# Last batch's normalise-and-rotate tail spread over VectorE, ScalarE and GpSimd, with the start-up loads redistributed between two DMA queues

A Trainium2 kernel in raw Bass, reviewed for correctness before it was run.

## The reference

~~~python
import numpy as np
import jax
import jax.numpy as jnp
def _softmax(x, axis=-1):
    return jax.nn.softmax(x, axis=axis)
def _gelu(x):
    return jax.nn.gelu(x, approximate=True)
def _silu(x):
    return jax.nn.silu(x)
def _sigmoid(x):
    return jax.nn.sigmoid(x)
def _layernorm(x, axis=-1, eps=1e-05):
    m = jnp.mean(x, axis=axis, keepdims=True)
    v = jnp.var(x, axis=axis, keepdims=True)
    return (x - m) / jnp.sqrt(v + eps)
def _scatter_add(tgt, idx, src, axis=0):
    return tgt.at[idx].add(src)
def _segment_sum(src, seg, n):
    return jax.ops.segment_sum(src, seg, n)
kernel_name = 'mk_cond_seq_d2_seqx_r2_f8fa6f'
def setup_inputs(seed: int=0):
    np.random.seed(seed)
    _w = jnp.asarray
    def _rec_inputs():
        import jax
        import jax.numpy as jnp
        _rk = jax.random.key(seed)
        x = -0.0002928 + 1 * jax.random.normal(jax.random.fold_in(_rk, 1), (8, 512, 512), jnp.float32)
        _lenS = 512 - jax.random.randint(jax.random.fold_in(_rk, 7), (8,), 0, max(1, 512 // 4) + 1, jnp.int32)
        _lenS2 = 512 - jax.random.randint(jax.random.fold_in(_rk, 8), (8,), 0, max(1, 512 // 4) + 1, jnp.int32)
        itok_B_0_7 = jax.random.randint(jax.random.fold_in(_rk, 11), (8,), 0, 8, jnp.int32)
        condB_theta = jax.random.uniform(jax.random.fold_in(_rk, 12), (8,), jnp.float32, 0.0, 0.983423)
        condB_phi = jax.random.uniform(jax.random.fold_in(_rk, 13), (8,), jnp.float32, 0.0, 0.961312)
        return (x, itok_B_0_7, condB_theta, condB_phi)
    x, itok_B_0_7, condB_theta, condB_phi = _rec_inputs()
    def _L0_cond_setup():
        import jax, jax.numpy as jnp
        import numpy as np
        E, H, I = (8, 512, 2048)
        B, S = (4, 512)
        LN_EPS = 1e-12
        key = jax.random.key(seed)
        ks = jax.random.split(key, 8)
        x = jax.random.normal(ks[0], (B, S, H), dtype=jnp.float32)
        expert_idx = jax.random.randint(ks[1], (B,), 0, E, dtype=jnp.int64)
        Wi = jax.random.normal(ks[2], (E, H, I), dtype=jnp.float32) * 0.02
        bi = jnp.zeros((E, I), dtype=jnp.float32)
        Wo = jax.random.normal(ks[3], (E, I, H), dtype=jnp.float32) * 0.02
        bo = jnp.zeros((E, H), dtype=jnp.float32)
        gamma = jnp.ones((E, H), dtype=jnp.float32)
        beta = jnp.zeros((E, H), dtype=jnp.float32)
        return {'input_tensor': x, 'expert_idx': expert_idx, 'Wi': Wi, 'bi': bi, 'Wo': Wo, 'bo': bo, 'gamma': gamma, 'beta': beta}
    _L0_cond_all = _L0_cond_setup()
    _L0_cond_in = {k: v for k, v in _L0_cond_all.items() if k in ('Wi', 'bi', 'Wo', 'bo', 'gamma', 'beta')}
    del _L0_cond_all
    def _L1_cond_setup():
        import jax, jax.numpy as jnp
        import numpy as np
        key = jax.random.key(seed)
        k1, k2, k3 = jax.random.split(key, 3)
        B, N, D = (16, 2048, 512)
        embeddings = jax.random.normal(k1, (B, N, D), dtype=jnp.float32)
        theta = jax.random.uniform(k2, (B,), dtype=jnp.float32)
        phi = jax.random.uniform(k3, (B,), dtype=jnp.float32)
        return {'embeddings': embeddings, 'theta': theta, 'phi': phi}
    _L1_cond_all = _L1_cond_setup()
    _L1_cond_in = {k: v for k, v in _L1_cond_all.items() if k in ()}
    del _L1_cond_all
    return {'x': x, 'itok_B_0_7': itok_B_0_7, 'condB_theta': condB_theta, 'condB_phi': condB_phi, 'L0_cond_Wi': _L0_cond_in['Wi'], 'L0_cond_bi': _L0_cond_in['bi'], 'L0_cond_Wo': _L0_cond_in['Wo'], 'L0_cond_bo': _L0_cond_in['bo'], 'L0_cond_gamma': _L0_cond_in['gamma'], 'L0_cond_beta': _L0_cond_in['beta']}
def reference(x, itok_B_0_7, condB_theta, condB_phi, L0_cond_Wi, L0_cond_bi, L0_cond_Wo, L0_cond_bo, L0_cond_gamma, L0_cond_beta):
    import jax
    import jax.numpy as jnp
    def _L0_cond_ref(input_tensor, expert_idx, Wi, bi, Wo, bo, gamma, beta):
        import jax, jax.numpy as jnp
        import numpy as np
        E, H, I = (8, 512, 2048)
        B, S = (4, 512)
        LN_EPS = 1e-12
        Wi_b = Wi[expert_idx]
        bi_b = bi[expert_idx]
        Wo_b = Wo[expert_idx]
        bo_b = bo[expert_idx]
        g_b = gamma[expert_idx]
        be_b = beta[expert_idx]
        h = jax.nn.gelu(jnp.einsum('bsh,bhi->bsi', input_tensor, Wi_b) + bi_b[:, None, :], approximate=False)
        o = jnp.einsum('bsi,bih->bsh', h, Wo_b) + bo_b[:, None, :]
        r = o + input_tensor
        mu = jnp.mean(r, axis=-1, keepdims=True)
        var = jnp.mean(jnp.square(r - mu), axis=-1, keepdims=True)
        y = (r - mu) * jax.lax.rsqrt(var + LN_EPS)
        return y * g_b[:, None, :] + be_b[:, None, :]
    def _L1_cond_ref(embeddings, theta, phi):
        import jax, jax.numpy as jnp
        import numpy as np
        B, N, D = embeddings.shape
        e = embeddings.reshape(B, N, D // 4, 4)
        ct = jnp.cos(theta)[:, None, None]
        st = jnp.sin(theta)[:, None, None]
        cp = jnp.cos(phi)[:, None, None]
        sp = jnp.sin(phi)[:, None, None]
        x0, x1, x2, x3 = (e[..., 0], e[..., 1], e[..., 2], e[..., 3])
        out = jnp.stack([x0 * ct + x1 * st, -x0 * st + x1 * ct, x2 * cp + x3 * sp, -x2 * sp + x3 * cp], axis=-1)
        return out.reshape(B, N, D)
    x = _L0_cond_ref(x, itok_B_0_7, L0_cond_Wi, L0_cond_bi, L0_cond_Wo, L0_cond_bo, L0_cond_gamma, L0_cond_beta)
    x = _L1_cond_ref(x, condB_theta, condB_phi)
    return x
_drawn_inputs = setup_inputs
def setup_inputs(seed=0):
    import zlib
    import numpy as np
    out = dict(_drawn_inputs(seed))
    spreads = {'L0_cond_bi': (0.0, 0.1),
     'L0_cond_bo': (0.0, 0.1),
     'L0_cond_gamma': (1.0, 0.2),
     'L0_cond_beta': (0.0, 0.1)}
    factors = {}
    for name, (base, spread) in spreads.items():
        noise = np.random.default_rng([zlib.crc32(name.encode()), seed]).standard_normal(out[name].shape)
        drawn = base * np.exp(spread * noise) if base else spread * noise
        out[name] = jnp.asarray(drawn.astype(out[name].dtype))
    for name, factor in factors.items():
        out[name] = (out[name] * factor).astype(out[name].dtype)
    return out
~~~

## The kernel before

This version passed the check below.

~~~python
from contextlib import ExitStack
import numpy as np
import concourse.bass as bass
from concourse import mybir
F32 = mybir.dt.float32
F32R = mybir.dt.float32r
I32 = mybir.dt.int32
ALU = mybir.AluOpType
ACT = mybir.ActivationFunctionType
P = 128
LN_EPS = 1e-12
RING = 4
LAG = 2
def build(nc, xT, x_rows, experts, angles, weights, biases, params, out):
    BATCHES, _, KC, S = xT.shape
    E, TILES, _, TILE_W = weights.shape
    SB = x_rows.shape[2]
    H = x_rows.shape[3]
    WI = KC * P
    EARLY = TILES - LAG
    GROUPS = TILES // RING
    assert TILE_W == WI + H and GROUPS * RING == TILES and H == S == 512
    with ExitStack() as ctx:
        def sb(name, shape, dt):
            return ctx.enter_context(nc.sbuf_tensor(name, shape, dt))
        def sem(name):
            return ctx.enter_context(nc.semaphore(name))
        x_raw = sb("x_raw", [P, KC, S], F32)
        x_high = sb("x_high", [P, KC, S], F32R)
        x_low = sb("x_low", [P, KC, S], F32R)
        x_residual = sb("x_residual", [P, SB, H], F32)
        param = sb("param", [P, 3, H], F32)
        w_raw = sb("w_raw", [P, RING, TILE_W], F32)
        w_high = sb("w_high", [P, RING, TILE_W], F32R)
        w_low = sb("w_low", [P, RING, TILE_W], F32R)
        hidden = sb("hidden", [P, RING, S], F32)
        h_high = sb("h_high", [P, RING, S], F32R)
        h_low = sb("h_low", [P, RING, S], F32R)
        rows = sb("rows", [P, SB, H], F32)
        direct = sb("direct", [P, H], F32)
        crossed = sb("crossed", [P, H], F32)
        result = sb("result", [P, SB, H], F32)
        stats = sb("stats", [P, nc.vector.BN_STATS_DIM], F32)
        moments = sb("moments", [P, SB, nc.vector.BN_AGGR_DIM], F32)
        var_eps = sb("var_eps", [P, 1], F32)
        epsilon = sb("epsilon", [P, 1], F32)
        minus_half = sb("minus_half", [P, 1], F32)
        rstd = sb("rstd", [P, SB], F32)
        gain_direct = sb("gain_direct", [P, 2, H], F32)
        gain_crossed = sb("gain_crossed", [P, 2, H], F32)
        shift = sb("shift", [P, 2, H], F32)
        beta_direct = sb("beta_direct", [P, H], F32)
        beta_crossed = sb("beta_crossed", [P, H], F32)
        table_loader = sb("table_loader", [P, 1], F32)
        expert = sb("expert", [1, BATCHES], I32)
        bias = sb("bias", [P, E * TILES], F32)
        angle = sb("angle", [P, BATCHES * 2], F32)
        turns = sb("turns", [P, BATCHES * 2], F32)
        whole_turns = sb("whole_turns", [P, BATCHES * 2], I32)
        turned = sb("turned", [P, 4, BATCHES * 2], F32)
        to_cos = sb("to_cos", [P, BATCHES * 2], F32)
        sine = sb("sine", [P, BATCHES * 2], F32)
        cosine = sb("cosine", [P, BATCHES * 2], F32)
        cos4 = sb("cos4", [P, BATCHES, 4], F32)
        sin4 = sb("sin4", [P, BATCHES, 4], F32)
        h_bank = ctx.enter_context(nc.psum_tensor("h_bank", [P, RING, S], F32))
        row_bank = ctx.enter_context(nc.psum_tensor("row_bank", [P, SB, H], F32))
        w_landed = [sem(f"w_landed{i}") for i in range(RING)]
        x_landed = [sem(f"x_landed{k}") for k in range(KC)]
        residual_landed = sem("residual_landed")
        param_landed = sem("param_landed")
        wi_landed = sem("wi_landed")
        expert_landed = sem("expert_landed")
        bias_landed = sem("bias_landed")
        angle_landed = sem("angle_landed")
        stored = sem("stored")
        last_stored = sem("last_stored")
        x_high_ready = sem("x_high_ready")
        x_split = sem("x_split")
        w_high_ready = sem("w_high_ready")
        w_split = sem("w_split")
        wi_high_ready = sem("wi_high_ready")
        wi_split = sem("wi_split")
        hidden_summed = sem("hidden_summed")
        hidden_ready = sem("hidden_ready")
        h_high_ready = sem("h_high_ready")
        h_split = sem("h_split")
        tile_used = sem("tile_used")
        rows_summed = sem("rows_summed")
        rows_taken = sem("rows_taken")
        residual_ready = sem("residual_ready")
        moments_ready = sem("moments_ready")
        eps_added = sem("eps_added")
        rstd_ready = sem("rstd_ready")
        scaled = sem("scaled")
        rotated = sem("rotated")
        normalized = sem("normalized")
        beta_scaled = sem("beta_scaled")
        tables_ready = sem("tables_ready")
        result_free = sem("result_free")
        trig_step = sem("trig_step")
        angles_ready = sem("angles_ready")
        trig_ready = sem("trig_ready")
        constant_ready = sem("constant_ready")
        def copy_of(b):
            return int(isinstance(b, int) and b == BATCHES - 1)
        def is_first(n):
            return isinstance(n, int) and n == 0
        def pairs(ap):
            return ap.rearrange("p (j two) -> p j two", two=2)
        block = ctx.enter_context(nc.Block())
        @block.sync
        def _(sp):
            def expert_of(b):
                return sp.value_load(expert[0:1, bass.ds(b, 1)], min_val=0, max_val=E - 1)
            def load_tile(e, t, slot):
                sp.dma_start(w_raw[:, slot, :], weights[e, t]).then_inc(w_landed[slot], 16)
            def load_batch(b, last=False):
                e = expert_of(b)
                for t in range(TILES - RING):
                    if t == RING + 1:
                        if not is_first(b):
                            sp.wait_ge(rows_taken, SB * b)
                        sp.dma_start(x_residual[:], x_rows[b]).then_inc(residual_landed, 16)
                        if not is_first(b):
                            sp.wait_ge(tables_ready, b)
                        sp.dma_start(param[:], params[bass.ds(e, 1)].to_broadcast([P, 3, H])) \
                            .then_inc(param_landed, 16)
                    sp.wait_ge(w_split, TILES * b + t + 1)
                    load_tile(e, t + RING, t % RING)
                if last:
                    return
                sp.wait_ge(x_split, KC * (b + 1))
                for k in range(KC):
                    sp.dma_start(x_raw[:, k, :], xT[b + 1][:, k, :]).then_inc(x_landed[k], 16)
                e_next = expert_of(b + 1)
                for slot in range(RING):
                    sp.wait_ge(w_split, TILES * (b + 1) - RING + slot + 1)
                    load_tile(e_next, slot, slot)
            sp.dma_start(expert[:], experts).then_inc(expert_landed, 16)
            sp.wait_ge(expert_landed, 16)
            e_first = expert_of(0)
            sp.dma_start(w_raw[:, 0, :WI], weights[e_first, 0][:, :WI]).then_inc(wi_landed, 16)
            sp.dma_start(w_raw[:, 0, WI:], weights[e_first, 0][:, WI:]).then_inc(w_landed[0], 16)
            for slot in range(1, RING):
                load_tile(e_first, slot, slot)
            sp.dma_start(angle[:], angles.to_broadcast([P, BATCHES * 2])).then_inc(angle_landed, 16)
            load_batch(0)
            with sp.Fori(1, BATCHES - 1) as b:
                load_batch(b)
            load_batch(BATCHES - 1, last=True)
            for s in range(SB):
                sp.wait_ge(normalized, SB * (BATCHES - 1) + s + 1)
                sp.dma_start(out[BATCHES - 1, s], result[:, s, :]).then_inc(last_stored, 16)
            sp.wait_ge(stored, 16 * SB * (BATCHES - 1))
            sp.wait_ge(last_stored, 16 * SB)
        @block.tensor
        def _(pe):
            def three_products(bank, stationary, moving, first, last):
                (s_high, s_low), (m_high, m_low) = stationary, moving
                pe.matmul(bank, s_high, m_high, start=first, stop=False)
                pe.matmul(bank, s_high, m_low, start=False, stop=False)
                return pe.matmul(bank, s_low, m_high, start=False, stop=last)
            def sum_hidden(b, t, slot):
                if is_first(b) and is_first(t):
                    pe.wait_ge(wi_split, 1)
                else:
                    pe.wait_ge(w_split, TILES * b + t + 1)
                for k in range(KC):
                    if isinstance(t, int) and t == 0:
                        pe.wait_ge(x_split, KC * b + k + 1)
                    cols = slice(k * P, (k + 1) * P)
                    mm = three_products(h_bank[:, slot, :],
                                        (w_high[:, slot, cols], w_low[:, slot, cols]),
                                        (x_high[:, k, :], x_low[:, k, :]), k == 0, k == KC - 1)
                mm.then_inc(hidden_summed, 1)
            def add_share(slot, s, first, last):
                cols = slice(s * P, (s + 1) * P)
                return three_products(row_bank[:, s, :],
                                      (h_high[:, slot, cols], h_low[:, slot, cols]),
                                      (w_high[:, slot, WI:], w_low[:, slot, WI:]), first, last)
            def add_tile(b, t, slot, first=False):
                pe.wait_ge(h_split, TILES * b + t + 1)
                if is_first(b) and first:
                    pe.wait_ge(w_split, 1)
                for s in range(SB):
                    if first and not is_first(b):
                        pe.wait_ge(rows_taken, SB * (b - 1) + s + 1)
                    mm = add_share(slot, s, first, False)
                mm.then_inc(tile_used, 1)
            def close_rows(b, s, tiles):
                for t in tiles:
                    pe.wait_ge(h_split, TILES * b + t + 1)
                    mm = add_share(t % RING, s, False, t == TILES - 1)
                mm.then_inc(rows_summed, 1)
            def batch(b, last=False):
                for t in range(LAG):
                    sum_hidden(b, t, t)
                for t in range(LAG, RING):
                    sum_hidden(b, t, t)
                    add_tile(b, t - LAG, t - LAG, first=(t == LAG))
                with pe.Fori(1, GROUPS - 1) as g:
                    for j in range(RING):
                        sum_hidden(b, g * RING + j, j)
                        add_tile(b, g * RING + (j - LAG), (j - LAG) % RING)
                for j in range(RING):
                    t = TILES - RING + j
                    sum_hidden(b, t, j)
                    if t - LAG < TILES - RING or not last:
                        add_tile(b, t - LAG, (j - LAG) % RING)
                if not last:
                    for s in range(SB):
                        close_rows(b, s, range(EARLY, TILES))
                else:
                    pe.wait_ge(h_split, TILES * b + EARLY)
                    for s in range(SB // 2):
                        for t in range(TILES - RING, EARLY):
                            add_share(t % RING, s, False, False)
                    for s in range(SB // 2):
                        close_rows(b, s, range(EARLY, TILES))
                    for s in range(SB // 2, SB):
                        close_rows(b, s, range(TILES - RING, TILES))
            batch(0)
            with pe.Fori(1, BATCHES - 1) as b:
                batch(b)
            batch(BATCHES - 1, last=True)
        @block.scalar
        def _(act):
            def high_x(b, chunks=range(KC)):
                for k in chunks:
                    act.wait_ge(x_landed[k], 16 * (b + 1))
                    act.copy(x_high[:, k, :], x_raw[:, k, :]).then_inc(x_high_ready, 1)
            def high_w(b, group, slot):
                act.wait_ge(w_landed[slot], 16 * (GROUPS * b + group + 1))
                act.copy(w_high[:, slot, :], w_raw[:, slot, :]).then_inc(w_high_ready, 1)
            def activate(b, e, t, slot):
                act.wait_ge(hidden_summed, TILES * b + t + 1)
                act.activation(hidden[:, slot, :], h_bank[:, slot, :], ACT.Gelu,
                               bias=bias[:, bass.ds(TILES * e + t, 1)]).then_inc(hidden_ready, 1)
                act.wait_ge(hidden_ready, TILES * b + t + 1)
                act.copy(h_high[:, slot, :], hidden[:, slot, :]).then_inc(h_high_ready, 1)
            def high_ahead(b, group, j):
                t = group * RING + j
                slot = (j + LAG) % RING
                if isinstance(t, int) and t < RING - LAG:
                    if not is_first(b):
                        act.wait_ge(rows_summed, SB * b)
                else:
                    act.wait_ge(tile_used, EARLY * b + t + (LAG - RING + 1))
                high_w(b, group + (j + LAG) // RING, slot)
            def sines():
                act.wait_ge(angles_ready, 1)
                act.activation(sine[:], turned[:, 3, :], ACT.Sin)
                act.activation(cosine[:], to_cos[:], ACT.Sin).then_inc(trig_ready, 1)
            def batch(b, last=False):
                e = act.value_load(expert[0:1, bass.ds(b, 1)], min_val=0, max_val=E - 1)
                for t in range(RING):
                    if t < LAG:
                        high_ahead(b, 0, t)
                    activate(b, e, t, t)
                    if t >= LAG:
                        high_ahead(b, 0, t)
                if is_first(b):
                    sines()
                with act.Fori(1, GROUPS - 1) as g:
                    for j in range(RING):
                        activate(b, e, g * RING + j, j)
                        high_ahead(b, g, j)
                for j in range(RING - LAG):
                    activate(b, e, (GROUPS - 1) * RING + j, j)
                    high_ahead(b, GROUPS - 1, j)
                activate(b, e, TILES - 2, (TILES - 2) % RING)
                if not last:
                    act.wait_ge(tile_used, EARLY * b + EARLY - 1)
                    high_w(b + 1, 0, 0)
                activate(b, e, TILES - 1, (TILES - 1) % RING)
                if not last:
                    high_x(b + 1)
                    act.wait_ge(tile_used, EARLY * b + EARLY)
                    high_w(b + 1, 0, 1)
            for k in range(KC):
                act.dma_start(x_raw[:, k, :], xT[0][:, k, :]).then_inc(x_landed[k], 16)
            act.dma_start(bias[:], biases).then_inc(bias_landed, 16)
            act.wait_ge(constant_ready, 1)
            act.activation(table_loader[:], minus_half[:], ACT.Gelu)
            high_x(0, range(1))
            act.wait_ge(wi_landed, 16)
            act.copy(w_high[:, 0, :WI], w_raw[:, 0, :WI]).then_inc(wi_high_ready, 1)
            high_x(0, range(1, KC))
            act.wait_ge(w_landed[0], 16)
            act.copy(w_high[:, 0, WI:], w_raw[:, 0, WI:]).then_inc(w_high_ready, 1)
            high_w(0, 0, 1)
            act.wait_ge(expert_landed, 16)
            act.wait_ge(bias_landed, 16)
            batch(0)
            with act.Fori(1, BATCHES - 1) as b:
                batch(b)
            batch(BATCHES - 1, last=True)
        @block.vector
        def _(dve):
            def as_f32(ap):
                return ap.bitcast(F32)
            def low_x(b, chunks=range(KC)):
                for k in chunks:
                    dve.wait_ge(x_high_ready, KC * b + k + 1)
                    dve.tensor_tensor(x_low[:, k, :], x_raw[:, k, :], as_f32(x_high[:, k, :]),
                                      ALU.subtract).then_inc(x_split, 1)
            def low_w(b, t, slot):
                dve.wait_ge(w_high_ready, TILES * b + t + 1)
                dve.tensor_tensor(w_low[:, slot, :], w_raw[:, slot, :], as_f32(w_high[:, slot, :]),
                                  ALU.subtract).then_inc(w_split, 1)
            def low_h(b, t, slot):
                dve.wait_ge(h_high_ready, TILES * b + t + 1)
                dve.tensor_tensor(h_low[:, slot, :], hidden[:, slot, :], as_f32(h_high[:, slot, :]),
                                  ALU.subtract).then_inc(h_split, 1)
            def take_rows(b, s):
                dve.wait_ge(residual_ready, b + 1)
                dve.wait_ge(rows_summed, SB * b + s + 1)
                dve.tensor_tensor(rows[:, s, :], row_bank[:, s, :], x_residual[:, s, :],
                                  ALU.add).then_inc(rows_taken, 1)
            def take_moments(b, s):
                n = SB * b + s + 1
                dve.wait_ge(rows_taken, n)
                dve.bn_stats(stats[:], rows[:, s, :])
                dve.drain()
                dve.bn_aggr(moments[:, s, :], stats[:]).then_inc(moments_ready, 1)
            def scale_rows(b, s):
                dve.wait_ge(moments_ready, SB * b + s + 1)
                dve.wait_ge(tables_ready, b + 1)
                for to, gain in ((direct, gain_direct), (crossed, gain_crossed)):
                    op = dve.scalar_tensor_tensor(out=to[:], in0=rows[:, s, :], scalar=moments[:, s, 0:1],
                                                  in1=gain[:, copy_of(b), :], op0=ALU.subtract, op1=ALU.mult)
                op.then_inc(scaled, 1)
            def rotate_rows(b, s):
                n = SB * b + s + 1
                dve.wait_ge(scaled, n)
                for i in range(2):
                    op = dve.tensor_tensor(pairs(direct[:])[:, :, i], pairs(direct[:])[:, :, i],
                                           pairs(crossed[:])[:, :, 1 - i], ALU.add)
                op.then_inc(rotated, 1)
                dve.wait_ge(rotated, n)
                dve.wait_ge(rstd_ready, n)
                dve.wait_ge(result_free, b + 1)
                dve.scalar_tensor_tensor(out=result[:, s, :], in0=direct[:], scalar=rstd[:, s:s + 1],
                                         in1=shift[:, copy_of(b), :], op0=ALU.mult, op1=ALU.add).then_inc(normalized, 1)
            finish = {0: take_moments, 1: scale_rows, 2: rotate_rows}
            def reduce_angles():
                two_pi = 2 * np.pi
                part1 = float(np.float32(np.round(two_pi * 2**8) / 2**8))
                part2 = float(np.float32(np.round((two_pi - part1) * 2**20) / 2**20))
                part3 = float(np.float32(two_pi - part1 - part2))
                steps = 0
                def in_turn(op):
                    nonlocal steps
                    steps += 1
                    op.then_inc(trig_step, 1)
                    dve.wait_ge(trig_step, steps)
                dve.wait_ge(angle_landed, 16)
                in_turn(dve.tensor_scalar(turns[:], angle[:], float(1 / two_pi), None, ALU.mult))
                in_turn(dve.tensor_copy(whole_turns[:], turns[:]))
                in_turn(dve.tensor_copy(turns[:], whole_turns[:]))
                former_part = angle[:]
                for i, part in enumerate((part1, part2, part3)):
                    in_turn(dve.scalar_tensor_tensor(out=turned[:, i, :], in0=turns[:], scalar=-part,
                                                     in1=former_part, op0=ALU.mult, op1=ALU.add))
                    former_part = turned[:, i, :]
                pi = float(np.nextafter(np.float32(np.pi), np.float32(0)))
                in_turn(dve.tensor_scalar(turned[:, 3, :], turned[:, 2, :], pi, -pi, ALU.min, ALU.max))
                in_turn(dve.scalar_tensor_tensor(out=to_cos[:], in0=turned[:, 3, :], scalar=-1.0,
                                                 in1=turned[:, 3, :], op0=ALU.mult, op1=ALU.max))
                dve.tensor_scalar(to_cos[:], to_cos[:], -1.0, float(np.pi / 2), ALU.mult, ALU.add) \
                    .then_inc(angles_ready, 1)
            def batch(b, former, last=False):
                if former is not None:
                    for s in range(SB):
                        take_rows(former, s)
                for group in range(GROUPS):
                    for j in range(RING):
                        t = group * RING + j
                        if t < LAG:
                            low_w(b, t + LAG, (j + LAG) % RING)
                        low_h(b, t, j)
                        if LAG <= t < EARLY:
                            low_w(b, t + LAG, (j + LAG) % RING)
                        if former is not None and j in finish:
                            finish[j](former, group)
                        if is_first(b) and t == LAG:
                            reduce_angles()
                        if t == TILES - 2 and not last:
                            low_w(b + 1, 0, 0)
                if not last:
                    low_x(b + 1)
                    low_w(b + 1, 1, 1)
            low_x(0, range(1))
            dve.wait_ge(wi_high_ready, 1)
            dve.tensor_tensor(w_low[:, 0, :WI], w_raw[:, 0, :WI], as_f32(w_high[:, 0, :WI]),
                              ALU.subtract).then_inc(wi_split, 1)
            low_x(0, range(1, KC))
            dve.wait_ge(w_high_ready, 1)
            dve.tensor_tensor(w_low[:, 0, WI:], w_raw[:, 0, WI:], as_f32(w_high[:, 0, WI:]),
                              ALU.subtract).then_inc(w_split, 1)
            low_w(0, 1, 1)
            batch(0, None)
            with dve.Fori(1, BATCHES - 1) as b:
                batch(b, b - 1)
            batch(BATCHES - 1, BATCHES - 2, last=True)
            for s in range(SB):
                take_rows(BATCHES - 1, s)
                for stage in finish.values():
                    stage(BATCHES - 1, s)
        @block.gpsimd
        def _(pool):
            def finish_rows(b, s):
                n = SB * b + s + 1
                pool.wait_ge(moments_ready, n)
                pool.tensor_tensor(var_eps[:], moments[:, s, 1:2], epsilon[:], ALU.add).then_inc(eps_added, 1)
                pool.wait_ge(eps_added, n)
                pool.tensor_tensor(rstd[:, s:s + 1], var_eps[:], minus_half[:], ALU.pow) \
                    .then_inc(rstd_ready, 1)
                if not copy_of(b):
                    pool.wait_ge(normalized, n)
                    pool.dma_start(out[b, s], result[:, s, :]).then_inc(stored, 16)
            def add_bias(b):
                pool.wait_ge(param_landed, 16 * (b + 1))
                pool.wait_ge(residual_landed, 16 * (b + 1))
                for s in range(SB):
                    op = pool.tensor_tensor(x_residual[:, s, :], x_residual[:, s, :], param[:, 2, :],
                                            ALU.add)
                op.then_inc(residual_ready, 1)
            def make_tables(b):
                def by_four(ap):
                    return ap.rearrange("p (j four) -> p j four", four=4)
                def turn(four):
                    return four[:, bass.ds(b, 1), :].to_broadcast([P, H // 4, 4])
                for to, which, four in ((beta_direct[:], 1, cos4), (beta_crossed[:], 1, sin4),
                                        (gain_direct[:, copy_of(b), :], 0, cos4),
                                        (gain_crossed[:, copy_of(b), :], 0, sin4)):
                    op = pool.tensor_tensor(by_four(to), by_four(param[:, which, :]), turn(four),
                                            ALU.mult)
                op.then_inc(beta_scaled, 1)
                pool.wait_ge(beta_scaled, b + 1)
                for i in range(2):
                    op = pool.tensor_tensor(pairs(shift[:, copy_of(b), :])[:, :, i], pairs(beta_direct[:])[:, :, i],
                                            pairs(beta_crossed[:])[:, :, 1 - i], ALU.add)
                op.then_inc(tables_ready, 1)
            def batch(b, former):
                if former is not None:
                    for s in range(SB // 2):
                        finish_rows(former, s)
                add_bias(b)
                if copy_of(b):
                    make_tables(b)
                if former is not None:
                    for s in range(SB // 2, SB):
                        finish_rows(former, s)
                if not copy_of(b):
                    make_tables(b)
                if former is None:
                    pool.sem_inc(result_free, 1)
                else:
                    pool.wait_ge(stored, 16 * SB * (former + 1))
                    pool.sem_inc(result_free, 1)
            pool.memset(epsilon[:], LN_EPS)
            pool.memset(minus_half[:], -0.5).then_inc(constant_ready, 1)
            pool.wait_ge(trig_ready, 1)
            by_angle = lambda ap: ap.rearrange("p b (a two) -> p (b a) two", two=2)
            for i in range(2):
                pool.tensor_copy(by_angle(cos4[:])[:, :, i], cosine[:])
                op = pool.tensor_scalar(by_angle(sin4[:])[:, :, i], sine[:], float(2 * i - 1), None, ALU.mult)
            op.then_inc(constant_ready, 1)
            pool.wait_ge(constant_ready, 2)
            batch(0, None)
            with pool.Fori(1, BATCHES - 1) as b:
                batch(b, b - 1)
            batch(BATCHES - 1, BATCHES - 2)
            for s in range(SB):
                finish_rows(BATCHES - 1, s)
def kernel(x, itok_B_0_7, condB_theta, condB_phi, L0_cond_Wi, L0_cond_bi, L0_cond_Wo, L0_cond_bo,
           L0_cond_gamma, L0_cond_beta):
    import concourse.bacc as bacc
    from concourse.bass_utils import run_bass_kernel_spmd
    x, Wi, Wo = (np.asarray(a) for a in (x, L0_cond_Wi, L0_cond_Wo))
    B, S, H = x.shape
    E, _, I = Wi.shape
    KC, TILES, SB = H // P, I // P, S // P
    laid = {
        "xT": x.transpose(0, 2, 1).reshape(B, KC, P, S).transpose(0, 2, 1, 3),
        "x_rows": x.reshape(B, SB, P, H).transpose(0, 2, 1, 3),
        "experts": np.asarray(itok_B_0_7).reshape(1, B),
        "angles": np.stack([np.asarray(condB_theta), np.asarray(condB_phi)], 1).reshape(1, 2 * B),
        "weights": np.concatenate([
            Wi.reshape(E, KC, P, TILES, P).transpose(0, 3, 2, 1, 4).reshape(E, TILES, P, KC * P),
            Wo.reshape(E, TILES, P, H)], axis=3),
        "biases": np.asarray(L0_cond_bi).reshape(E * TILES, P).T,
        "params": np.stack([np.asarray(a) for a in (L0_cond_gamma, L0_cond_beta, L0_cond_bo)], 1),
    }
    nc = bacc.Bacc("TRN2", target_bir_lowering=False, num_devices=1)
    arrays, args = {}, []
    for name, a in laid.items():
        arrays[name + "_dram"] = a = np.ascontiguousarray(a)
        args.append(nc.dram_tensor(name + "_dram", a.shape, mybir.dt.from_np(a.dtype), kind="ExternalInput").ap())
    out = nc.dram_tensor("out_dram", (B, SB, P, H), F32, kind="ExternalOutput").ap()
    build(nc, *args, out)
    result = run_bass_kernel_spmd(nc, [arrays], core_ids=[0])
    return result.results[0]["out_dram"].reshape(B, S, H)
~~~

## The change

After the last batch no matmul work remains to hide the layer-norm and rotation, so the change pipelines that tail over three engines. For the first three row blocks ScalarE forms the negated centred rows and later the rstd scaling, GpSimd forms the crossed product and the final shift, and VectorE keeps the moments, the direct product and the rotation. The fourth block stays on the old VectorE path. At start-up, half of the first x chunks and the bias table move from the ScalarE queue to the sync queue so that the first tiles are ready sooner.

~~~diff
--- before.py
+++ after.py
@@ -38,12 +38,16 @@
         h_low = sb("h_low", [P, RING, S], F32R)
         rows = sb("rows", [P, SB, H], F32)
         direct = sb("direct", [P, H], F32)
         crossed = sb("crossed", [P, H], F32)
+        minus_centred = sb("minus_centred", [P, SB - 1, H], F32)
+        minus_crossed = sb("minus_crossed", [P, SB - 1, H], F32)
+        turned_rows = sb("turned_rows", [P, SB - 1, H], F32)
+        unshifted = sb("unshifted", [P, SB - 1, H], F32)
         result = sb("result", [P, SB, H], F32)
         stats = sb("stats", [P, nc.vector.BN_STATS_DIM], F32)
         moments = sb("moments", [P, SB, nc.vector.BN_AGGR_DIM], F32)
-        var_eps = sb("var_eps", [P, 1], F32)
+        var_eps = sb("var_eps", [P, SB], F32)
         epsilon = sb("epsilon", [P, 1], F32)
         minus_half = sb("minus_half", [P, 1], F32)
         rstd = sb("rstd", [P, SB], F32)
         gain_direct = sb("gain_direct", [P, 2, H], F32)
@@ -94,8 +98,14 @@
         rstd_ready = sem("rstd_ready")
         scaled = sem("scaled")
         rotated = sem("rotated")
         normalized = sem("normalized")
+        centred = sem("centred")
+        crossed_ready = sem("crossed_ready")
+        direct_ready = sem("direct_ready")
+        rows_turned = sem("rows_turned")
+        rows_scaled = sem("rows_scaled")
+        rows_shifted = sem("rows_shifted")
         beta_scaled = sem("beta_scaled")
         tables_ready = sem("tables_ready")
         result_free = sem("result_free")
         trig_step = sem("trig_step")
@@ -140,18 +150,25 @@
             sp.dma_start(expert[:], experts).then_inc(expert_landed, 16)
             sp.wait_ge(expert_landed, 16)
             e_first = expert_of(0)
             sp.dma_start(w_raw[:, 0, :WI], weights[e_first, 0][:, :WI]).then_inc(wi_landed, 16)
+            for k in range(KC // 2, KC):
+                sp.dma_start(x_raw[:, k, :], xT[0][:, k, :]).then_inc(x_landed[k], 16)
             sp.dma_start(w_raw[:, 0, WI:], weights[e_first, 0][:, WI:]).then_inc(w_landed[0], 16)
-            for slot in range(1, RING):
+            load_tile(e_first, 1, 1)
+            sp.dma_start(bias[:], biases).then_inc(bias_landed, 16)
+            for slot in range(2, RING):
                 load_tile(e_first, slot, slot)
             sp.dma_start(angle[:], angles.to_broadcast([P, BATCHES * 2])).then_inc(angle_landed, 16)
             load_batch(0)
             with sp.Fori(1, BATCHES - 1) as b:
                 load_batch(b)
             load_batch(BATCHES - 1, last=True)
             for s in range(SB):
-                sp.wait_ge(normalized, SB * (BATCHES - 1) + s + 1)
+                if s < SB - 1:
+                    sp.wait_ge(rows_shifted, s + 1)
+                else:
+                    sp.wait_ge(normalized, SB * (BATCHES - 1) + 1)
                 sp.dma_start(out[BATCHES - 1, s], result[:, s, :]).then_inc(last_stored, 16)
             sp.wait_ge(stored, 16 * SB * (BATCHES - 1))
             sp.wait_ge(last_stored, 16 * SB)
         @block.tensor
@@ -277,11 +294,10 @@
                 if not last:
                     high_x(b + 1)
                     act.wait_ge(tile_used, EARLY * b + EARLY)
                     high_w(b + 1, 0, 1)
-            for k in range(KC):
+            for k in range(KC // 2):
                 act.dma_start(x_raw[:, k, :], xT[0][:, k, :]).then_inc(x_landed[k], 16)
-            act.dma_start(bias[:], biases).then_inc(bias_landed, 16)
             act.wait_ge(constant_ready, 1)
             act.activation(table_loader[:], minus_half[:], ACT.Gelu)
             high_x(0, range(1))
             act.wait_ge(wi_landed, 16)
@@ -295,8 +311,20 @@
             batch(0)
             with act.Fori(1, BATCHES - 1) as b:
                 batch(b)
             batch(BATCHES - 1, last=True)
+            def scale_turned(s):
+                act.wait_ge(rows_turned, s + 1)
+                act.wait_ge(rstd_ready, SB * (BATCHES - 1) + s + 1)
+                act.activation(unshifted[:, s, :], turned_rows[:, s, :], ACT.Copy,
+                               scale=rstd[:, s:s + 1]).then_inc(rows_scaled, 1)
+            for s in range(SB - 1):
+                act.wait_ge(moments_ready, SB * (BATCHES - 1) + s + 1)
+                act.activation(minus_centred[:, s, :], rows[:, s, :], ACT.Identity,
+                               bias=moments[:, s, 0:1], scale=-1.0).then_inc(centred, 1)
+                if s > 0:
+                    scale_turned(s - 1)
+            scale_turned(SB - 2)
         @block.vector
         def _(dve):
             def as_f32(ap):
                 return ap.bitcast(F32)
@@ -332,15 +360,17 @@
                                                   in1=gain[:, copy_of(b), :], op0=ALU.subtract, op1=ALU.mult)
                 op.then_inc(scaled, 1)
             def rotate_rows(b, s):
                 n = SB * b + s + 1
+                if copy_of(b):
+                    n = SB * b + 1
                 dve.wait_ge(scaled, n)
                 for i in range(2):
                     op = dve.tensor_tensor(pairs(direct[:])[:, :, i], pairs(direct[:])[:, :, i],
                                            pairs(crossed[:])[:, :, 1 - i], ALU.add)
                 op.then_inc(rotated, 1)
                 dve.wait_ge(rotated, n)
-                dve.wait_ge(rstd_ready, n)
+                dve.wait_ge(rstd_ready, SB * b + s + 1)
                 dve.wait_ge(result_free, b + 1)
                 dve.scalar_tensor_tensor(out=result[:, s, :], in0=direct[:], scalar=rstd[:, s:s + 1],
                                          in1=shift[:, copy_of(b), :], op0=ALU.mult, op1=ALU.add).then_inc(normalized, 1)
             finish = {0: take_moments, 1: scale_rows, 2: rotate_rows}
@@ -403,24 +433,46 @@
             batch(0, None)
             with dve.Fori(1, BATCHES - 1) as b:
                 batch(b, b - 1)
             batch(BATCHES - 1, BATCHES - 2, last=True)
-            for s in range(SB):
-                take_rows(BATCHES - 1, s)
-                for stage in finish.values():
-                    stage(BATCHES - 1, s)
+            def turn_shared(s):
+                dve.wait_ge(crossed_ready, s + 1)
+                dve.wait_ge(direct_ready, s + 1)
+                for i in range(2):
+                    op = dve.tensor_tensor(pairs(turned_rows[:, s, :])[:, :, i],
+                                           pairs(turned_rows[:, s, :])[:, :, i],
+                                           pairs(minus_crossed[:, s, :])[:, :, 1 - i], ALU.subtract)
+                op.then_inc(rows_turned, 1)
+            b = BATCHES - 1
+            for s in range(SB - 1):
+                take_rows(b, s)
+                take_moments(b, s)
+                dve.wait_ge(moments_ready, SB * b + s + 1)
+                if s == 0:
+                    dve.wait_ge(tables_ready, b + 1)
+                dve.scalar_tensor_tensor(out=turned_rows[:, s, :], in0=rows[:, s, :],
+                                         scalar=moments[:, s, 0:1], in1=gain_direct[:, copy_of(b), :],
+                                         op0=ALU.subtract, op1=ALU.mult).then_inc(direct_ready, 1)
+                if s > 0:
+                    turn_shared(s - 1)
+            take_rows(b, SB - 1)
+            take_moments(b, SB - 1)
+            turn_shared(SB - 2)
+            scale_rows(b, SB - 1)
+            rotate_rows(b, SB - 1)
         @block.gpsimd
         def _(pool):
-            def finish_rows(b, s):
+            def make_rstd(b, s):
                 n = SB * b + s + 1
                 pool.wait_ge(moments_ready, n)
-                pool.tensor_tensor(var_eps[:], moments[:, s, 1:2], epsilon[:], ALU.add).then_inc(eps_added, 1)
+                pool.tensor_tensor(var_eps[:, s:s + 1], moments[:, s, 1:2], epsilon[:], ALU.add).then_inc(eps_added, 1)
                 pool.wait_ge(eps_added, n)
-                pool.tensor_tensor(rstd[:, s:s + 1], var_eps[:], minus_half[:], ALU.pow) \
+                pool.tensor_tensor(rstd[:, s:s + 1], var_eps[:, s:s + 1], minus_half[:], ALU.pow) \
                     .then_inc(rstd_ready, 1)
-                if not copy_of(b):
-                    pool.wait_ge(normalized, n)
-                    pool.dma_start(out[b, s], result[:, s, :]).then_inc(stored, 16)
+            def finish_rows(b, s):
+                make_rstd(b, s)
+                pool.wait_ge(normalized, SB * b + s + 1)
+                pool.dma_start(out[b, s], result[:, s, :]).then_inc(stored, 16)
             def add_bias(b):
                 pool.wait_ge(param_landed, 16 * (b + 1))
                 pool.wait_ge(residual_landed, 16 * (b + 1))
                 for s in range(SB):
@@ -472,10 +524,21 @@
             batch(0, None)
             with pool.Fori(1, BATCHES - 1) as b:
                 batch(b, b - 1)
             batch(BATCHES - 1, BATCHES - 2)
-            for s in range(SB):
-                finish_rows(BATCHES - 1, s)
+            def shift_shared(s):
+                pool.wait_ge(rows_scaled, s + 1)
+                pool.tensor_tensor(result[:, s, :], unshifted[:, s, :], shift[:, copy_of(BATCHES - 1), :],
+                                   ALU.add).then_inc(rows_shifted, 1)
+            for s in range(SB - 1):
+                make_rstd(BATCHES - 1, s)
+                pool.wait_ge(centred, s + 1)
+                pool.tensor_tensor(minus_crossed[:, s, :], minus_centred[:, s, :],
+                                   gain_crossed[:, copy_of(BATCHES - 1), :], ALU.mult).then_inc(crossed_ready, 1)
+                if s > 0:
+                    shift_shared(s - 1)
+            make_rstd(BATCHES - 1, SB - 1)
+            shift_shared(SB - 2)
 def kernel(x, itok_B_0_7, condB_theta, condB_phi, L0_cond_Wi, L0_cond_bi, L0_cond_Wo, L0_cond_bo,
            L0_cond_gamma, L0_cond_beta):
     import concourse.bacc as bacc
     from concourse.bass_utils import run_bass_kernel_spmd
~~~

## The check

The check is the build for the chip, then a run in the instruction-level simulator with its race detector on. The run must end, and the outputs must be finite and agree with the reference within bounds. The ways it can end:

A. it passes
B. a data race: two accesses to the same memory (SBUF, PSUM or DRAM) that nothing orders, a PSUM bank conflict among them
C. a semaphore race: a wait that different increments can meet, or an increment or clear that is not ordered with a wait and can change what the wait sees
D. deadlock or hang: instructions wait on each other for ever, whether the build finds the cycle, the simulator stops, or the run times out
E. NaN or inf turns up in an output or on the way
F. wrong values: finite, but they differ from the reference by more than the check allows
G. a read of memory that was never written or still holds another tile's data, or an access out of bounds
H. the build refuses the kernel: no space, an operand or instruction that the hardware rules do not allow, or a check of the builder such as low-precision accumulation
I. the chip stops the program with an error

## The review, before the run

Sizes used: BATCHES=8, SB=4, KC=4, TILES=16. The tail is b=7, so `copy_of(b)` is 1.

**Counts on semaphores shared with earlier batches.**
- `scaled`, `rotated` and `normalized` each reach 28 after batches 0 to 6. The tail calls `scale_rows` and `rotate_rows` only for s=3, so each ends at 29.
- `rotate_rows` sets `n = SB * b + 1` = 29, and sync waits for `normalized` at 29. Both match.
- The `rstd_ready` wait was separated from `n`. It asks for `SB * b + s + 1` = 32, and `make_rstd` still runs for all four s, so 32 is reached.
- `moments_ready`, `rows_taken` and `eps_added` still run from 29 to 32.
- Each of the six new semaphores has one incrementing engine and counts 1 to 3.

**Cycle check.**
- VectorE issues `turn_shared(s-1)` after the direct product of s. It needs `crossed_ready` s, which needs `centred` s, which needs only moments s-1.
- GpSimd emits the crossed product of s before `shift_shared(s-1)`. ScalarE emits `centred` for s before `scale_turned(s-1)`.
- VectorE runs `take_moments(b, 3)` before `turn_shared(2)`, so GpSimd's last `make_rstd` cannot block it.
- No wait points at a later instruction of its own chain.

**New buffers.**
- `minus_centred`, `minus_crossed`, `turned_rows` and `unshifted` have one slot per s and are never refilled.
- The in-place rotation follows `dve.wait_ge(direct_ready, s + 1)`. Its two ops touch disjoint even and odd columns.
- Incrementing `rows_turned` on the last op only relies on in-order completion, as `residual_ready` already did.

**Old buffers with new readers or writers.**
- `rows`: ScalarE reads after `moments_ready`, which follows VectorE's own `rows_taken` wait. Nobody rewrites `rows` afterwards.
- `stats`: each later `bn_stats` comes after a `moments_ready` wait for the preceding `bn_aggr`.
- `rstd`: GpSimd waited for `normalized` of batch 6 before overwriting it. ScalarE waits for `rstd_ready`.
- `var_eps` now has a column per s. This matters because GpSimd no longer waits for `normalized` between tail blocks.
- `result`: GpSimd now writes blocks 0 to 2. Its own `pool.wait_ge(stored, 16 * SB * (former + 1))` at the end of batch 7 drains the old stores. VectorE's block 3 still waits for `result_free` at 8. Sync reads each block after `rows_shifted` or `normalized`.
- `gain_crossed`, now read by GpSimd itself: the `beta_scaled` wait covers its write.
- `shift`, now read by GpSimd itself: there is no direct wait on `tables_ready`, so this place deserves the least trust. The order is transitive. VectorE waits for `tables_ready` at s=0, then raises `rows_turned`; ScalarE waits for that and raises `rows_scaled`; `shift_shared` waits for `rows_scaled`. It holds.

**Start-up.**
- Chunks 2 and 3 and the bias still raise the same semaphores by 16. Sync waits for nothing after `expert_landed` before issuing them.
- The next x load still waits for `x_split`, so no `x_landed[k]` has two loads in flight.

**PSUM.** VectorE still reads `row_bank[:, s, :]` after `rows_summed`. Each s is one 2 KiB bank, so PE writes for later blocks fall in other banks.

**Numerics.** `minus_centred` is mean − x. Subtracting its product with `gain_crossed` adds (x − mean)·gain_crossed from the partner column, as before. Scaling by rstd and adding shift reproduces the old formula in fp32.

**Build.** The new buffers add 24 KiB, for roughly 172 KiB per partition. The Trainium skill's SBUF page puts usable space at about 208 KiB. The semaphore total is near 50. Identity takes a per-partition bias and Copy a per-partition scale. The ScalarE page allows pointer scale and bias and lists both functions as filler in every table set. The remaining doubt is a builder restriction on Copy's operands, but only its scale is a pointer here.

Chances: A 92%, B 2.5%, C 1%, D 1%, E 0.5%, F 1%, G 0.5%, H 1%, I 0.5%.

Forecast: A

## The result

The version passed the check.

## An earlier try

An earlier version of this change failed with a data race:

~~~text
RaceCondition: Single-core race (core 0)
WRITE(var_eps) without proper synchronization with prior op READ(var_eps) which is Pool instruction #177, but this WRITE is only synchronized with Pool instructions through #176.
Prior Instruction I-3036 :  PL TensorTensor wait:S[eps_added]>=29 out=[dt.float32@rstd_set:[[4, 128], [1, 1]]] in=[dt.float32@var_eps_set:[[1, 128], [1, 1]], dt.float32@minus_half_set:[[1, 128], [1, 1]]] op=AluOpType.pow  update:S[rstd_ready]++1
Current Instruction I-3040 :  PL TensorTensor wait:S[moments_ready]>=30 out=[dt.float32@var_eps_set:[[1, 128], [1, 1]]] in=[dt.float32@moments_set+3:[[8, 128], [1, 1]], dt.float32@epsilon_set:[[1, 128], [1, 1]]] op=AluOpType.add  update:S[eps_added]++1
~~~

From that version to this one:

~~~diff
--- before.py
+++ after.py
@@ -46,7 +46,7 @@
         result = sb("result", [P, SB, H], F32)
         stats = sb("stats", [P, nc.vector.BN_STATS_DIM], F32)
         moments = sb("moments", [P, SB, nc.vector.BN_AGGR_DIM], F32)
-        var_eps = sb("var_eps", [P, 1], F32)
+        var_eps = sb("var_eps", [P, SB], F32)
         epsilon = sb("epsilon", [P, 1], F32)
         minus_half = sb("minus_half", [P, 1], F32)
         rstd = sb("rstd", [P, SB], F32)
@@ -464,9 +464,9 @@
             def make_rstd(b, s):
                 n = SB * b + s + 1
                 pool.wait_ge(moments_ready, n)
-                pool.tensor_tensor(var_eps[:], moments[:, s, 1:2], epsilon[:], ALU.add).then_inc(eps_added, 1)
+                pool.tensor_tensor(var_eps[:, s:s + 1], moments[:, s, 1:2], epsilon[:], ALU.add).then_inc(eps_added, 1)
                 pool.wait_ge(eps_added, n)
-                pool.tensor_tensor(rstd[:, s:s + 1], var_eps[:], minus_half[:], ALU.pow) \
+                pool.tensor_tensor(rstd[:, s:s + 1], var_eps[:, s:s + 1], minus_half[:], ALU.pow) \
                     .then_inc(rstd_ready, 1)
             def finish_rows(b, s):
                 make_rstd(b, s)
~~~

## Which parts matter

Each of these was run through the same check:

- the change without its part at lines 144 to 153 (from `sp.dma_start(w_raw[:, 0, WI:], weights[e_first, 0][:, WI:]).then_inc(w`) of the kernel before: deadlocked ("DeadlockException: Deadlock detected! / simulate(): machine quiescent with 62 timeline(s) still parked — deadlock: /   core 0 I-1644: parked on SemWait { wait: SyncWait { sync_type: semaphore, id: 106, ant_name: Some("x_landed2"), wait_mode: sem_ge_imm, wait_value: Some(16), wait_reg: None }, receive_overhead_ns: 8 }")
- the change without its part at lines 281 to 299 (from `for k in range(KC):`) of the kernel before: failed with a data race ("RaceCondition: Single-core race (core 0) / WRITE(x_raw) without proper synchronization with prior op WRITE(x_raw) that updates x_landed2 to 16, but this WRITE only waited on x_landed2 >= 0. Both are SDMA packets (numbered per (queue, engine) ring, over the whole run, in the order their producers registered them): prior is packets on HWDGE queue of Activation (qActDynamicHW) engines 0,1,2,3,4,5,6,7,8,9,10,11,12,13,14,15 (#2 on engine 0); current is packets on HWDGE queue of SP (qSPDynamicHW) engines 0,1,2,3,4,5,6,7,8,9,10,11,12,13,14,15 (#2 on engine 0): ")
- the change without its part at lines 407 to 477 (from `for s in range(SB):`) of the kernel before: was refused by the build ("AssertionError: tensor_tensor free size mismatch: AP[0] has 4 elements per partition, AP[1] has 1 elements per partition /   line 441, in build: @block.gpsimd /   line 504, in _: batch(b, b - 1)")

## Why

The new tail holds because each handoff between engines is behind a semaphore wait. The one small buffer that would have been reused too early now has a column per row block.

**`var_eps`.** GpSimd's add writes it and GpSimd's pow reads it. In the tail of the kernel before, VectorE ran `rotate_rows` for block s before `take_moments` of block s+1. `rotate_rows` waits for `rstd_ready`, so GpSimd's wait for the next `moments_ready` implied that the pow of block s had finished. The new tail takes moments for all four blocks before VectorE waits for any tail `rstd_ready`, so that implication is gone.

The earlier try kept `var_eps` at `[P, 1]` and was stopped exactly there. The prior read waits on `eps_added` 29 = 4·7+0+1, the pow of b=7, s=0. The current write waits on `moments_ready` 30 = 4·7+1+1, the add of b=7, s=1. With `var_eps = sb("var_eps", [P, SB], F32)` and `var_eps[:, s:s + 1]` the two touch different columns. Across batches, column s is reused only after `pool.wait_ge(normalized, SB * b + s + 1)`, which follows the `rstd_ready` wait.

**Shape and use must agree.** With the VectorE and GpSimd tail left out, the old `var_eps[:]` met the new four-column buffer. The build refused it: "AP[0] has 4 elements per partition, AP[1] has 1 elements per partition".

**Start-up loads.** ScalarE issues `for k in range(KC // 2):` and sync issues `for k in range(KC // 2, KC):`, so each chunk is loaded once.
- Without sync's part, ScalarE parks in `high_x(0, range(1, KC))` on `x_landed2` at 16. Sync's next load of that chunk comes later in code order, in `load_batch`, after its `w_split` waits. The first of these needs `w_high_ready` 1, which ScalarE raises only after that `high_x`. The run deadlocked.
- Without ScalarE's part, both queues load chunk 2 and the detector reports two unordered writes of `x_raw`.

**`shift`.** GpSimd writes it in `make_tables` and reads it in `shift_shared` with no direct wait. VectorE's `dve.wait_ge(tables_ready, b + 1)` at s=0 precedes the `rows_turned` increments. ScalarE waits for those before raising `rows_scaled`, and `shift_shared` waits for that. It may not be the only order: `make_tables` also precedes GpSimd's tail adds, `make_rstd` waits for those adds through `eps_added`, and the race report counts Pool instructions as synchronized "through" the one waited for. No run removes the s=0 wait.

**`result`.** GpSimd's `pool.wait_ge(stored, 16 * SB * (former + 1))` asks for 448 with `former` = 6, so the old stores have read the buffer before `shift_shared` writes it.

**Counts.** `scaled`, `rotated` and `normalized` stop at 29, while `rstd_ready` runs to 32. This is why `rotate_rows` has `n = SB * b + 1` for the first two and `SB * b + s + 1` for `rstd_ready`. Keeping the old `SB * b + s + 1` for both would leave VectorE waiting for `scaled` 32 (not run).

**Not settled.** The left-out runs for sync and ScalarE also dropped those engines' tail code, but the reports name start-up faults, so they test nothing in the tail. No run removes one tail wait alone, and no run shows how much time is saved.

## On a chip

The Trainium skill's "SBUF — State Buffer" page says a VectorE instruction with two SBUF inputs contends with a GpSimd instruction that reads SBUF; the new tail runs such instructions on both engines, so its gain in time is open. Nothing shown compares the chip's results for the float32r products, Gelu or GpSimd's pow with the simulator's.

## The review in hindsight

The forecast was right. What decided it was following each new buffer and each shared count to a line, among them the chain for `shift` through `tables_ready`, `rows_turned` and `rows_scaled`, and the split between 29 and 32.

Two of its reasons are flawed. The cycle check says `centred` "needs only moments s-1", but ScalarE's third `centred` also stands behind `scale_turned(0)`, which waits for `rows_turned` 1. No cycle results, since VectorE raises that before it waits for `crossed_ready` 3. The other flaw weighs more. The review says of `var_eps`: "This matters because GpSimd no longer waits for `normalized` between tail blocks." In the kernel before, `finish_rows` already skipped that wait in the last batch, under `if not copy_of(b):`. The order lost was on VectorE's side: the old tail ran `rotate_rows`, with its `rstd_ready` wait, before the next block's `take_moments`, and the new one does not. Reading the old VectorE tail loop beside the new one would have shown this. The verdict on the buffer, that its columns were needed, was correct, and the earlier try confirms it.

## What to carry to other kernels

When a serial tail is pipelined over engines, look for scratch buffers whose reuse was safe only because another engine's next signal came after a wait on the last result. Moving that wait can remove the order even where the lines that use the buffer are unchanged. Either give each trip its own slot, and check what orders that slot's next use, or add a wait; change every use with the shape. When loads move from one queue to another, check that each is issued exactly once: here leaving out one half deadlocked and leaving out the other raced.
